# A change to a kernel

A Trainium2 kernel in raw Bass. Each change is traced through the code before it is run; then its result is given, and at the end why.

## The inputs

The reference program's inputs, by name, type and shape:

~~~text
L0_attn_inputs: float32 [4, 1024, 128]
L0_attn_nu_log: float32 [128]
L0_attn_theta_log: float32 [128]
L0_attn_B_re: float32 [128, 128]
L0_attn_B_im: float32 [128, 128]
L0_attn_C_re: float32 [128, 128]
L0_attn_C_im: float32 [128, 128]
L0_attn_D: float32 [128]
L0_attn_gamma_log: float32 [128]
L0_ffn_router_w: float32 [8, 128]
L0_ffn_router_b: float32 [8]
L0_ffn_w1: float32 [8, 1024, 128]
L0_ffn_b1: float32 [8, 1024]
L0_ffn_w2: float32 [8, 128, 512]
L0_ffn_b2: float32 [8, 128]
~~~

## The kernel

This version passes the check below. Parts that the changes do not touch are left out, as marked.

~~~python
from contextlib import ExitStack
import concourse.bass as bass
from concourse import mybir
FP32 = mybir.dt.float32
FP16 = mybir.dt.float16
I32 = mybir.dt.int32
ACT = mybir.ActivationFunctionType
ALU = mybir.AluOpType
AX = mybir.AxisListType.X
P = 128
BATCH, SEQ = 4, 1024
TOK = BATCH * SEQ
GT = SEQ // P
NE, HID, TOPK = 8, 512, 2
HB = HID // P
SLOT = 256
NTILE = TOPK * TOK // SLOT + NE - 1
REG = TOK + SLOT
ROWW = P + 2
WS = 16.0
OUTSIDE = 1 << 20
BIG = 3.0e38
TWO_PI = 6.283185307179586
PI = 3.14159274
LOG2_E, LN2_HIGH, LN2_LOW = 1.4426950408889634, 0.693359375, -2.12194440e-4
TWO_PI_PARTS = (6.28125, 0.0019350051879882812, 3.0199159819e-7)
EPS = 1e-5
BUFS = 2
STEP = 4
PEEL = 6
H0, H1 = 1, 1 + (NTILE - PEEL) // STEP
REST = PEEL + (H1 - H0) * STEP
HALF = SEQ // 2
CHUNK = 4
NC = SEQ // CHUNK
CQ = GT // CHUNK
TURNS = SEQ.bit_length() - 1
def macaron_block(nc, x, nu_log, theta_log, b_re, b_im, c_re_t, c_im_t, d_vec, gamma_log,
                  router_t, router_b, w1_t, b1_t, w2_t, b2, out):
    ctx = ExitStack()
    with ctx:
        def sb(name, shape, dt=FP32):
            return ctx.enter_context(nc.sbuf_tensor(name, shape, dt))
        def sem(name):
            return ctx.enter_context(nc.semaphore(name))
        rows_dram = [nc.dram_tensor(f"rows{f}", [NE * REG + SLOT, ROWW], FP32, kind="Internal").ap() for f in range(2)]
        y_dram = [nc.dram_tensor(f"y{f}", [TOPK * TOK, P], FP32, kind="Internal").ap() for f in range(2)]
        xres = sb("xres", [P, BATCH, GT, P])
        yin = sb("yin", [P, 2, TOPK, GT, P])
        xn = sb("xn", [P, 2, GT, P])
# ... lines 51 to 60 left out
        before = sb("before", [P, P], FP16)
# ... lines 62 to 138 left out
        bank = [ctx.enter_context(nc.psum_tensor(f"bank{i}", [P, 512], FP32)) for i in range(8)]
        up_ps, y_ps, t_ps = bank[0:4], bank[4:6], bank[6:8]
        rows16 = rows[:, :, :, :, 0:P].bitcast(FP16)
        xt16 = xt[:, :, :, 0:P].bitcast(FP16)
        logit_ps, rank_ps = bank[2], bank[3]
# ... lines 144 to 146 left out
        s_w = [sem(f"s_w{i}") for i in range(2)]
        s_pool = sem("s_pool")
        s_b2 = sem("s_b2")
        s_const = sem("s_const")
        s_wh = sem("s_wh")
        s_wl = sem("s_wl")
        s_b1u = sem("s_b1u")
        s_rstd = sem("s_rstd")
        s_xn = sem("s_xn")
        s_tr = sem("s_tr")
        s_xnt = sem("s_xnt")
        s_hi = sem("s_hi")
        s_low = sem("s_low")
        s_ypair = sem("s_ypair")
        s_logit = sem("s_logit")
        s_lg = sem("s_lg")
        s_dif = sem("s_dif")
        s_edif = sem("s_edif")
        s_oh = sem("s_oh")
        s_rank = sem("s_rank")
        s_slot = sem("s_slot")
        s_sent = sem("s_sent")
        s_cnt = sem("s_cnt")
        s_tab = sem("s_tab")
        s_pad = sem("s_pad")
# ... lines 172 to 177 left out
        s_up = [sem(f"s_up{j}") for j in range(HB)]
        s_gate = [sem(f"s_gate{j}") for j in range(HB)]
        s_act = [sem(f"s_act{j}") for j in range(HB)]
        s_acth = [sem(f"s_acth{i}") for i in range(2)]
        s_actl = [sem(f"s_actl{i}") for i in range(2)]
        s_down = sem("s_down")
        s_yout = sem("s_yout")
        s_ygo = sem("s_ygo")
        s_xgo = sem("s_xgo")
        s_ysent = [sem(f"s_ysent{i}") for i in range(STEP)]
        s_yin = [sem(f"s_yin{i}") for i in range(2)]
        s_x1 = sem("s_x1")
        s_row = sem("s_row")
        s_bpow = sem("s_bpow")
        s_btr = sem("s_btr")
        s_bt = sem("s_bt")
        s_bu = sem("s_bu")
        s_bud = sem("s_bud")
        s_prod = sem("s_prod")
        s_cx = sem("s_cx")
        s_x2 = sem("s_x2")
        s_x3 = sem("s_x3")
        s_out = sem("s_out")
        order = [("ffn", 0, g) for g in range(BATCH)]
        order += [("lru", 0, 0), ("lru", 0, 1)]
        for g in range(BATCH):
            order += [("ffn", 1, g)] + ([("lru", 0, g + 2)] if g + 2 < BATCH else [])
        number = {inst: n for n, inst in enumerate(order)}
        def xnt_of(n):
            kind, f, g = order[n]
            return g % 2 if kind == "lru" else 2
        def sent_before(f, tile):
            count = lambda n: (n - tile % STEP + STEP - 1) // STEP
            return f * count(NTILE) + count(tile)
        def wait(eng, semaphore, value):
            if not (isinstance(value, int) and value <= 0):
                eng.wait_ge(semaphore, value)
        def expert_tiles(eng, f, tile):
            def peeled(t):
                tile(t, t, lambda u: f * NTILE + t + u, lambda u, each: each * sent_before(f, t + u))
            for t in range(PEEL):
                peeled(t)
            with eng.Fori(H0, H1) as h:
                made = {}
                def value(step, const):
                    if (step, const) not in made:
                        made[step, const] = eng.snap(h * step + const)
                    return made[step, const]
                for t in range(PEEL, PEEL + STEP):
                    tile(t, value(STEP, t - STEP), lambda u: value(STEP, f * NTILE + t + u - STEP),
                         lambda u, each: value(each, each * (sent_before(f, t + u) - 1)))
            for t in range(REST, NTILE):
                peeled(t)
        block = ctx.enter_context(nc.Block())
        @block.sync
        def _(sp):
            small = [(rwt[:, :], router_t), (rbb[:, :], router_b.partition_broadcast(P)),
                     (b1g[:, :, :], b1_t), (b2b[:, 0, :], b2.partition_broadcast(2)),
                     (b_pow[:, 0, 0, :], b_re), (b_pow[:, 1, 0, :], b_im), (c_pow[:, 0, 0, :], c_re_t), (c_pow[:, 1, 0, :], c_im_t),
                     (vec[:, 0:1], nu_log), (vec[:, 1:2], theta_log), (vec[:, 3:4], d_vec), (vec[:, 2:3], gamma_log)]
            for g in range(BATCH):
                for c in range(2):
                    ts = slice(c * GT // 2, (c + 1) * GT // 2)
                    sp.dma_start(xres[:, g, ts, :], x[g].rearrange("(p t) d -> p t d", p=P)[:, ts, :])\
                        .then_inc(s_xin[g], 16)
                if g == 0:
                    for dst, src in small:
                        sp.dma_start(dst, src).then_inc(s_small, 16)
            for e in range(NE):
                if e >= 2:
                    sp.wait_ge(s_wl, 2 * (e - 1))
                sp.dma_start(wst[:, e % 2, 0:2 * HID], w1_t[:, e, :]).then_inc(s_w[e % 2], 16)
                sp.dma_start(wst[:, e % 2, 2 * HID:], w2_t[:, e, :]).then_inc(s_w[e % 2], 16)
            for f in range(2):
                sp.wait_ge(s_tab, f + 1)
                for e in range(NE):
                    row0 = sp.value_load(pad_i[0:1, f, e:e + 1], min_val=0, max_val=NE * REG - SLOT)
                    sp.dma_start(rows_dram[f][bass.ds(row0, SLOT), :].rearrange("(p r) w -> p r w", r=2),
                                 padrow[:, :, :]).then_inc(s_pad, 16)
                sp.dma_start(rows_dram[f][NE * REG:NE * REG + SLOT, :].rearrange("(p r) w -> p r w", r=2),
                             padrow[:, :, :]).then_inc(s_pad, 16)
                sp.wait_ge(s_sent, 16 * TOPK * BATCH * GT * (f + 1))
                sp.wait_ge(s_pad, 16 * (NE + 1) * (f + 1))
                def load(t, s, n, dma):
                    row0 = sp.value_load(toff_i[0:1, f, bass.ds(s, 1)], min_val=0, max_val=NE * REG)
                    wait(sp, s_t, n(1 - STEP))
                    wait(sp, s_dest, n(1 - STEP))
                    sp.dma_start(xt[:, t % STEP, :, :],
                                 rows_dram[f][bass.ds(row0, SLOT), :].rearrange("(p r) w -> p r w", r=2))\
                        .then_inc(s_xt[t % STEP], 16)
                    expert = sp.value_load(tex_i[0:1, f, bass.ds(s, 1)], min_val=0, max_val=NE - 1)
                    wait(sp, s_act[HB - 1], n(1 - STEP))
                    sp.dma_start(bias[:, t % STEP, :].unsqueeze(1), b1g[:, bass.ds(expert, 1), :])\
                        .then_inc(s_bias[t % STEP], 16)
                sp.wait_ge(s_b1u, 1)
                expert_tiles(sp, f, load)
                for t in range(NTILE - STEP, NTILE):
                    sp.wait_ge(s_ysent[t % STEP], 32 * (sent_before(f, t) + 1))
                for g in range(BATCH):
                    n = f * BATCH + g
                    if n >= 2:
                        sp.wait_ge(s_x1, n - 1)
                    for k in range(TOPK):
                        sp.dma_start(yin[:, n % 2, k, :, :],
                                     y_dram[f].rearrange("(k b p t) d -> k b p t d", k=TOPK, b=BATCH, p=P)[k, g])\
                            .then_inc(s_yin[n % 2], 16)
            for g in range(BATCH):
                sp.wait_ge(s_x1, BATCH + g + 1)
                sp.dma_start(out[g].rearrange("(p t) d -> p t d", p=P), xres[:, g, :, :]).then_inc(s_out, 16)
            sp.wait_ge(s_out, 16 * BATCH)
        @block.gpsimd
        def _(pool):
            pool.memset(ident[:, :], 0.0).then_inc(s_pool, 1)
            pool.memset(before[:, :], 1.0).then_inc(s_pool, 1)
            pool.iota(rev_i[:, 0:NE], pattern=[[-1, NE]], base=NE, channel_multiplier=0).then_inc(s_pool, 1)
            pool.iota(rev_i[:, NE:2 * NE], pattern=[[REG, NE]], base=0, channel_multiplier=0).then_inc(s_pool, 1)
            pool.iota(rev_i[:, 2 * NE:], pattern=[[1, NTILE]], base=0, channel_multiplier=0).then_inc(s_pool, 1)
            pool.iota(dest_i[:, :, :, :], pattern=[[TOK, TOPK], [SEQ, BATCH], [1, GT]], base=0,
                      channel_multiplier=GT).then_inc(s_pool, 1)
            pool.wait_ge(s_pool, 2)
            pool.affine_select(out=ident[:, :], in_=ident[:, :], compare_op=ALU.not_equal, fill=1.0, base=0,
                               pattern=[[-1, P]], channel_multiplier=1).then_inc(s_pool, 1)
            pool.affine_select(out=before[:, :], in_=before[:, :], compare_op=ALU.is_gt, fill=0.0, base=0,
                               pattern=[[1, P]], channel_multiplier=-1).then_inc(s_pool, 1)
            pool.memset(ones16[:, :], 1.0).then_inc(s_pool, 1)
            for m in range(TURNS):
                ins = pool.memset(double[:, m:m + 1], float(1 << m))
            ins.then_inc(s_pool, 1)
            def send_rows(f, g):
                pool.wait_ge(s_slot, f * BATCH + g + 1)
                for k in range(TOPK):
                    if k > 0:
                        pool.wait_ge(s_row, f * BATCH + g + 1)
                    for t in range(GT):
                        pool.indirect_dma_start(
                            out=rows_dram[f], out_offset=bass.IndirectOffsetOnAxis(ap=slot_i[:, k, f, g, t:t + 1], axis=0),
                            in_=rows[:, k, g, t, :], in_offset=None).then_inc(s_sent, 16)
            last_row = pool.to_reg(TOPK * TOK - 1)
            def take_meta(t, n, dma):
                pool.wait_ge(s_xt[t % STEP], dma(STEP, 16))
                wait(pool, s_ysent[t % STEP], dma(0, 32))
                pool.sem_inc(s_xgo, 1)
                pool.tensor_copy(dest[:, t % STEP, :], xt[:, t % STEP, :, P])
                pool.tensor_copy(weight[:, t % STEP, :], xt[:, t % STEP, :, P + 1]).then_inc(s_dest, 1)
            def send_y(f, t, n):
                pool.wait_ge(s_yout, n(1))
                pool.sem_inc(s_ygo, 1)
                for r in range(2):
                    pool.indirect_dma_start(
                        out=y_dram[f],
                        out_offset=bass.IndirectOffsetOnAxis(ap=dest[:, t % STEP, r:r + 1], axis=0),
                        in_=yout[:, t % STEP, r, :], in_offset=None, bounds_check=last_row,
                        oob_is_err=False).then_inc(s_ysent[t % STEP], 16)
            def pair_outputs(f, g):
                n = f * BATCH + g
                pool.wait_ge(s_yin[n % 2], 16 * TOPK * (n // 2 + 1))
                pool.tensor_tensor(yin[:, n % 2, 0, :, :], yin[:, n % 2, 0, :, :], yin[:, n % 2, 1, :, :],
                                   ALU.add).then_inc(s_ypair, 1)
            for f in range(2):
                for g in range(BATCH):
                    send_rows(f, g)
                take_meta(0, lambda u: f * NTILE + u, lambda u, each: each * sent_before(f, u))
                def tile(t, s, n, dma):
                    if t + 1 < NTILE:
                        take_meta(t + 1, lambda u: n(u + 1), lambda u, each: dma(u + 1, each))
                    send_y(f, t, n)
                expert_tiles(pool, f, tile)
                for g in range(BATCH):
                    pair_outputs(f, g)
        @block.scalar
        def _(act_e):
            def normalise(n):
                kind, f, g = order[n]
                act_e.wait_ge(s_rstd, n + 1)
                if n >= 2:
                    act_e.wait_ge(s_tr, 2 * (n - 1))
                    kind2, f2, g2 = order[n - 2]
                    if kind2 == "ffn":
                        act_e.wait_ge(s_low, f2 * BATCH + g2 + 1)
                for t in range(GT):
                    ins = nc.scalar.activation(xn[:, n % 2, t, :], xres[:, g, t, :], ACT.Identity,
                                               scale=rstd[:, n % 2, t:t + 1], bias=shift[:, n % 2, t:t + 1])
                ins.then_inc(s_xn, 1)
            def transposed(n):
                kind, f, g = order[n]
                if kind == "ffn" and f * BATCH + g > 0:
                    act_e.wait_ge(s_logit, f * BATCH + g)
                if kind == "lru" and g >= 2:
                    act_e.wait_ge(s_cx, 2 * (g - 1))
                for c in range(2):
                    act_e.wait_ge(s_tr, 2 * n + c + 1)
                    nc.scalar.copy(xnt[:, xnt_of(n), c * HALF:(c + 1) * HALF], t_ps[c][:, :]).then_inc(s_xnt, 1)
            def high_part(f, g):
                n = number["ffn", f, g]
                act_e.wait_ge(s_xn, n + 1)
                if f > 0:
                    act_e.wait_ge(s_sent, 16 * TOPK * BATCH * GT)
                nc.scalar.copy(rows16[:, 0, g, :, 0:P], xn[:, n % 2, :, :]).then_inc(s_hi, 1)
            def second_row(f, g):
                act_e.wait_ge(s_low, f * BATCH + g + 1)
                nc.scalar.copy(rows16[:, 1, g, :, :], rows16[:, 0, g, :, :]).then_inc(s_row, 1)
            def exp_dif(f, g):
                q = f * BATCH + g
                act_e.wait_ge(s_dif, q + 1)
                nc.scalar.activation(edif[:, q % 2, :], dif[:, q % 2, :], ACT.Exp).then_inc(s_edif, 1)
            def weight_high(e):
                act_e.wait_ge(s_w[e % 2], 32 * (e // 2 + 1))
                nc.scalar.mul(w1h[:, e * 2 * HID:(e + 1) * 2 * HID], wst[:, e % 2, 0:2 * HID], WS).then_inc(s_wh, 1)
                nc.scalar.mul(w2h[:, e * HB * P:(e + 1) * HB * P], wst[:, e % 2, 2 * HID:], WS).then_inc(s_wh, 1)
            normalise(0)
            transposed(0)
            high_part(0, 0)
# ... lines 390 to 398 left out
            nc.scalar.mul(b2b[:, 1, :], b2b[:, 0, :], WS * WS).then_inc(s_b2, 1)
            act_e.wait_ge(s_b2, 1)
            nc.scalar.copy(b2h[:, 0, 0:NE * P], b2b[:, 1, :]).then_inc(s_b2, 1)
            act_e.wait_ge(s_b2, 2)
            nc.scalar.mul(b2h[:, 1, 0:NE * P], b2h[:, 0, 0:NE * P], ident[0:2, 0:1]).then_inc(s_b2, 1)
            def gates(t, j, n):
                act_e.wait_ge(s_up[j], n(1))
                nc.scalar.activation(gate[:, j, :], up_ps[j][:, 0:SLOT], ACT.Silu, scale=1.0 / WS,
                                     bias=bias[:, t % STEP, j:j + 1]).then_inc(s_gate[j], 1)
            def act_high(t, half, n):
                act_e.wait_ge(s_act[2 * half + 1], n(1))
                if half == 0:
                    wait(act_e, s_down, n(1 - BUFS))
                nc.scalar.copy(acth[:, t % BUFS, 2 * half:2 * half + 2, :],
                               act[:, 2 * half:2 * half + 2, :]).then_inc(s_acth[half], 1)
            def weighted(t, n, dma):
                act_e.wait_ge(s_dest, n(1))
                wait(act_e, s_ysent[t % STEP], dma(0, 32))
                act_e.wait_ge(s_down, n(1))
                for r in range(2):
                    ins = nc.scalar.mul(yout[:, t % STEP, r, :], y_ps[t % BUFS][:, r * P:(r + 1) * P],
                                        weight[:, t % STEP, r:r + 1])
                ins.then_inc(s_yout, 1)
            def tile(t, s, n, dma):
                act_e.wait_ge(s_bias[t % STEP], dma(STEP, 16))
                gates(t, 0, n)
                gates(t, 1, n)
                gates(t, 2, n)
                act_high(t, 0, n)
                gates(t, 3, n)
                act_high(t, 1, n)
                if t >= 1:
                    weighted(t - 1, lambda u: n(u - 1), lambda u, each: dma(u - 1, each))
            for f in range(2):
                if f > 0:
                    for i in range(2):
                        act_e.wait_ge(s_btr, i + 1)
                        nc.scalar.copy(bt_pow[:, i, :, :].rearrange("p k d -> p (k d)"), y_ps[i][:, :]).then_inc(s_bt, 1)
                    act_e.wait_ge(s_btr, 3)
                    nc.scalar.copy(k_lag[:, :, :].rearrange("p k d -> p (k d)"), up_ps[3][:, :]).then_inc(s_bt, 1)
                    for g in range(2):
                        normalise(number["lru", 0, g])
                        transposed(number["lru", 0, g])
                    for g in range(BATCH):
# ... lines 443 to 449 left out
                        second_row(1, g)
                act_e.wait_ge(s_tab, f + 1)
                expert_tiles(act_e, f, tile)
                t = NTILE - 1
                weighted(t, lambda u: f * NTILE + t + u, lambda u, each: each * sent_before(f, t + u))
        @block.vector
        def _(dve):
            count = [0]
            def link(ins):
                count[0] += 1
                ins.then_inc(s_chain, 1)
                dve.wait_ge(s_chain, count[0])
            V = nc.vector
            def over_e(a):
                return a.unsqueeze(2).to_broadcast([P, GT, NE])
            def over_t(a):
                return a.unsqueeze(1).to_broadcast([P, GT, NE])
            V.memset(ones8[:, :], 1.0)
            V.memset(seen[:, :, 0, :], 0.0)
            link(V.memset(padrow[:, :, :], 0.0))
            link(V.memset(padrow[:, :, P:P + 1], float(OUTSIDE)))
            dve.wait_ge(s_pool, 9)
            V.tensor_copy(ident16[:, :], ident[:, :]).then_inc(s_const, 1)
            link(V.tensor_copy(rev_f[:, :], rev_i[:, :]))
# ... lines 474 to 476 left out
                                        dest_i[:, k, g, :].unsqueeze(2))
            link(ins)
            def measure(n):
                kind, f, g = order[n]
                for t in range(GT):
                    ins = V.bn_stats(bn[:, t, :], xres[:, g, t, :])
                link(ins)
                for t in range(GT):
                    ins = V.bn_aggr(mv[:, n % 2, t, :], bn[:, t, :])
                link(ins)
            def scales(n, count):
                if n + count > 2:
                    dve.wait_ge(s_xn, n + count - 2)
                of = slice(n % 2, n % 2 + count)
                r, r_i, half_i = rstd[:, of, :], rstd[:, of, :].bitcast(I32), guess_i[:, of, :]
                v, square, minus_half_v = [newton[:, i, of, :] for i in range(3)]
                link(V.tensor_scalar(v, mv[:, of, :, 1], EPS, None, ALU.add))
                V.tensor_scalar(minus_half_v, v, -0.5, None, ALU.mult)
                link(V.tensor_scalar(half_i, v.bitcast(I32), 1, None, ALU.logical_shift_right))
                link(V.tensor_scalar(r_i, half_i, -1.0, float(0x5f3759df), ALU.mult, ALU.add))
                for _ in range(3):
                    link(V.tensor_tensor(square, r, r, ALU.mult))
                    link(V.tensor_tensor(square, square, minus_half_v, ALU.mult))
                    link(V.scalar_tensor_tensor(r, square, 1.5, r, ALU.add, ALU.mult))
                V.scalar_tensor_tensor(shift[:, of, :], mv[:, of, :, 0], -1.0, r, ALU.mult, ALU.mult)\
                    .then_inc(s_rstd, count)
            def statistics(n):
                measure(n)
                scales(n, 1)
            def row_parts(f, g):
                n = number["ffn", f, g]
                dve.wait_ge(s_hi, f * BATCH + g + 1)
                V.tensor_tensor(rows16[:, 0, g, :, P:2 * P], xn[:, n % 2, :, :], rows16[:, 0, g, :, 0:P],
                                ALU.subtract).then_inc(s_low, 1)
            def pick(o, m):
                link(V.tensor_reduce(m[:, :], lg[:, :, :], AX, ALU.max))
                link(V.tensor_tensor(tmp8[:, :, :], lg[:, :, :], over_e(m[:, :]), ALU.is_ge))
                link(V.tensor_tensor(tmp8[:, :, :], tmp8[:, :, :], over_t(rev_f[:, 0:NE]), ALU.mult))
                link(V.tensor_reduce(rr[:, :], tmp8[:, :, :], AX, ALU.max))
                link(V.tensor_tensor(o[:, :, :], tmp8[:, :, :], over_e(rr[:, :]), ALU.is_equal))
            def choose(f, g):
                q = f * BATCH + g
                dve.wait_ge(s_logit, q + 1)
                link(V.tensor_tensor(lg[:, :, :], logit_ps[:, 0:GT * NE].rearrange("p (t e) -> p t e", e=NE),
                                     over_t(rbb[:, :]), ALU.add))
                pick(oh1, m1)
                link(V.scalar_tensor_tensor(lg[:, :, :].rearrange("p t e -> p (t e)"),
                                            oh1[:, :, :].rearrange("p t e -> p (t e)"), -BIG,
                                            lg[:, :, :].rearrange("p t e -> p (t e)"), ALU.mult, ALU.add))
                pick(oh2, m2)
                V.tensor_tensor(dif[:, q % 2, :], m2[:, :], m1[:, :], ALU.subtract).then_inc(s_dif, 1)
                V.tensor_tensor(oh[:, q % 2, :, :], oh1[:, :, :], oh2[:, :, :], ALU.add).then_inc(s_oh, 1)
                dve.wait_ge(s_oh, q + 1)
                link(V.tensor_reduce(seen1[:, :], oh[:, q % 2, :, :].rearrange("p t e -> p e t"), AX, ALU.add))
                V.tensor_tensor(seen[:, f, g + 1, :], seen[:, f, g, :], seen1[:, :], ALU.add).then_inc(s_lg, 1)
            def weights_and_slots(f, g):
                q = f * BATCH + g
                dve.wait_ge(s_edif, q + 1)
                link(V.tensor_scalar(den[:, :], edif[:, q % 2, :], 1.0, 2.0 * WS * WS, ALU.add, ALU.mult))
                link(V.reciprocal(wk[:, 0, :], den[:, :]))
                link(V.tensor_tensor(wk[:, 1, :], wk[:, 0, :], edif[:, q % 2, :], ALU.mult))
                for k in range(TOPK):
                    link(V.tensor_copy(rows[:, k, g, :, P + 1:P + 2], wk[:, k, :].unsqueeze(2)))
                dve.wait_ge(s_rank, q + 1)
                link(V.tensor_tensor(slotf[:, :, :], rank_ps[:, 0:GT * NE].rearrange("p (t e) -> p t e", e=NE),
                                     over_t(rev_f[:, NE:2 * NE]), ALU.add))
                for k, o in enumerate((oh1, oh2)):
                    link(V.tensor_tensor(tmp8[:, :, :], slotf[:, :, :], o[:, :, :], ALU.mult))
                    link(V.tensor_reduce(slot1[:, :], tmp8[:, :, :], AX, ALU.add))
                    ins = V.tensor_copy(slot_i[:, k, f, g, :], slot1[:, :])
                    if k == 0:
                        link(ins)
                ins.then_inc(s_slot, 1)
            def tile_table(f):
                dve.wait_ge(s_cnt, f + 1)
                link(V.tensor_copy(cnt[:, :], rank_ps[:, 128:128 + NE]))
                link(V.tensor_scalar(cnt_i[:, :], cnt[:, :], float(SLOT - 1), None, ALU.add))
                link(V.tensor_scalar(cnt_i[:, :], cnt_i[:, :], SLOT.bit_length() - 1, None, ALU.logical_shift_right))
                link(V.tensor_copy(ntile[:, :], cnt_i[:, :]))
                link(V.tensor_tensor_scan(upto[:, :], ones8[:, :], ntile[:, :], 0.0, ALU.mult, ALU.add))
                link(V.tensor_tensor(pad_i[:, f, :], cnt[:, :], rev_f[:, NE:2 * NE], ALU.add))
                tiles = rev_f[:, 2 * NE:]
                def grid(a):
                    return a.unsqueeze(1).to_broadcast([P, NTILE, NE])
                link(V.tensor_tensor(ge_hi[:, :, :], tiles.unsqueeze(2).to_broadcast([P, NTILE, NE]),
                                     grid(upto[:, :]), ALU.is_ge))
                link(V.tensor_reduce(tex[:, :], ge_hi[:, :, :], AX, ALU.add))
                link(V.tensor_tensor(ntile[:, :], upto[:, :], ntile[:, :], ALU.subtract))
                link(V.tensor_tensor(ge_lo[:, :, :], tiles.unsqueeze(2).to_broadcast([P, NTILE, NE]),
                                     grid(ntile[:, :]), ALU.is_ge))
                link(V.tensor_tensor(ge_lo[:, :, :], ge_lo[:, :, :], ge_hi[:, :, :], ALU.subtract))
                link(V.scalar_tensor_tensor(base8[:, :], ntile[:, :], -float(SLOT), rev_f[:, NE:2 * NE],
                                            ALU.mult, ALU.add))
                link(V.tensor_tensor(ge_lo[:, :, :], ge_lo[:, :, :], grid(base8[:, :]), ALU.mult))
                link(V.tensor_reduce(toff[:, :], ge_lo[:, :, :], AX, ALU.add))
                link(V.scalar_tensor_tensor(toff[:, :], tiles, float(SLOT), toff[:, :], ALU.mult, ALU.add))
                unused = ge_hi[:, :, NE - 1]
                link(V.scalar_tensor_tensor(ge_lo[:, :, 0], tiles, -float(SLOT), unused, ALU.mult, ALU.mult))
                link(V.scalar_tensor_tensor(ge_lo[:, :, 0], unused, float(NE * REG), ge_lo[:, :, 0],
                                            ALU.mult, ALU.add))
                link(V.tensor_tensor(toff_i[:, f, :], toff[:, :], ge_lo[:, :, 0], ALU.add))
                V.tensor_scalar(tex_i[:, f, :], tex[:, :], float(NE - 1), None, ALU.min).then_inc(s_tab, 1)
                dve.wait_ge(s_tab, f + 1)
            def weight_low(e):
                for i, (hi, lo, a, b) in enumerate(((w1h, w1l, 0, 2 * HID), (w2h, w2l, 2 * HID, 2 * HID + HB * P))):
                    w = b - a
                    dve.wait_ge(s_wh, 2 * e + i + 1)
                    V.scalar_tensor_tensor(lo[:, e * w:(e + 1) * w], wst[:, e % 2, a:b], WS, hi[:, e * w:(e + 1) * w],
                                           ALU.mult, ALU.subtract).then_inc(s_wl, 1)
            def horner(acc, z, coefficients):
                link(V.tensor_scalar(acc, z, coefficients[0], None, ALU.mult))
                for c in coefficients[1:-1]:
                    link(V.scalar_tensor_tensor(acc, acc, c, z, ALU.add, ALU.mult))
                link(V.tensor_scalar(acc, acc, coefficients[-1], None, ALU.add))
# ... lines 591 to 606 left out
            def magnitudes():
                exponential(lam[:, 0:3], vec[:, 0:3], 3)
                link(V.tensor_scalar(lam[:, 0:1], lam[:, 0:1], -1.0, None, ALU.mult))
                exponential(radius[:, 0:1], lam[:, 0:1], 1)
                link(V.tensor_tensor(radius[:, 1:2], radius[:, 0:1], radius[:, 0:1], ALU.mult))
                link(V.tensor_tensor(radius[:, 2:3], radius[:, 1:2], radius[:, 1:2], ALU.mult))
                V.tensor_scalar(diag_d[:, :], ident[:, :], vec[:, 3:4], None, ALU.mult)
                for i in range(2):
                    V.tensor_scalar(b_pow[:, i, 0, :], b_pow[:, i, 0, :], lam[:, 2:3], None, ALU.mult)
                V.memset(states[:, :, :, 0:1], 0.0)
                link(V.tensor_scalar(c_pow[:, 1, 0, :], c_pow[:, 1, 0, :], -1.0, None, ALU.mult))
            def turns_of_angle():
                dve.wait_ge(s_pool, 10)
                link(V.tensor_scalar(angle, double[:, :], lam[:, 1:2], None, ALU.mult))
                link(V.tensor_scalar(turns_i[:, :], angle, 1.0 / TWO_PI, None, ALU.mult))
# ... lines 622 to 652 left out
            def power_matrices():
# ... lines 654 to 661 left out
                made = [(b_pow, k, ALU.subtract, ALU.add) for k in range(1, CHUNK)]
                made += [(c_pow, k, ALU.add, ALU.subtract) for k in range(1, CHUNK + 1)]
                for n, (m, k, _, _) in enumerate(made):
                    im = p_im[:, column[k]:column[k] + 1]
# ... lines 666 to 675 left out
            def turn_tables():
                V.memset(ctab[:, 0:1], 1.0)
                link(V.memset(stab[:, 0:1], 0.0))
                for m in range(NC.bit_length() - 1):
                    n, a = 1 << m, m + CHUNK.bit_length() - 1
                    c_n, s_n = c_all[:, a:a + 1], s_all[:, a:a + 1]
                    V.tensor_scalar(rot[0][:, 0:n], stab[:, 0:n], s_n, None, ALU.mult)
                    link(V.tensor_scalar(rot[1][:, 0:n], ctab[:, 0:n], s_n, None, ALU.mult))
                    V.scalar_tensor_tensor(ctab[:, n:2 * n], ctab[:, 0:n], c_n, rot[0][:, 0:n],
                                           ALU.mult, ALU.subtract)
                    link(V.scalar_tensor_tensor(stab[:, n:2 * n], stab[:, 0:n], c_n, rot[1][:, 0:n],
                                                ALU.mult, ALU.add))
            def add_outputs(f, g):
                n = f * BATCH + g
                dve.wait_ge(s_ypair, n + 1)
                V.tensor_tensor(xres[:, g, :, :], xres[:, g, :, :], yin[:, n % 2, 0, :, :], ALU.add).then_inc(s_x1, 1)
                dve.wait_ge(s_x1, n + 1)
            def recurrence(g):
                dve.wait_ge(s_bu, g + 1)
                w_re, w_im = [ps[:, 0:NC].rearrange("n (q p) -> n p q", q=CQ) for ps in up_ps[0:2]]
                by_chunk = lambda a: a.rearrange("n (p q) -> n p q", q=CQ)
                V.tensor_tensor(by_chunk(rot[0]), by_chunk(ctab[:, :]), w_re, ALU.mult)
                V.tensor_tensor(by_chunk(rot[1]), by_chunk(stab[:, :]), w_im, ALU.mult)
                V.tensor_tensor(by_chunk(rot[2]), by_chunk(ctab[:, :]), w_im, ALU.mult)
                V.tensor_tensor(by_chunk(rot[3]), by_chunk(stab[:, :]), w_re, ALU.mult).then_inc(s_bud, 1)
                dve.wait_ge(s_bud, g + 1)
                V.tensor_tensor(rot[0], rot[0], rot[1], ALU.add)
                link(V.tensor_tensor(rot[2], rot[2], rot[3], ALU.subtract))
                decay = radius[:, 2:3].to_broadcast([P, NC])
                V.tensor_tensor_scan(yre, decay, rot[0], 0.0, ALU.mult, ALU.add)
                link(V.tensor_tensor_scan(yim, decay, rot[2], 0.0, ALU.mult, ALU.add))
                for r, y, tab in zip(rot, (yre, yim, yre, yim), (ctab, stab, stab, ctab)):
                    ins = V.tensor_tensor(r, y, tab[:, :], ALU.mult)
                link(ins)
                if g >= 2:
                    dve.wait_ge(s_cx, 2 * (g - 1))
                V.tensor_tensor(states[:, g % 2, 0, 1:], rot[0], rot[1], ALU.subtract)
                V.tensor_tensor(states[:, g % 2, 1, 1:], rot[2], rot[3], ALU.add).then_inc(s_prod, 1)
                dve.wait_ge(s_prod, g + 1)
            def add_recurrence(g):
                for c in range(2):
                    dve.wait_ge(s_cx, 2 * g + c + 1)
                    sl = xres[:, g, 4 * c:4 * c + 4, :].rearrange("p t d -> p (t d)")
                    ins = V.tensor_tensor(sl, sl, y_ps[c][:, :], ALU.add)
                ins.then_inc(s_x2, 1)
                dve.wait_ge(s_x2, g + 1)
            def first_statistics(g):
                dve.wait_ge(s_xin[g], 32)
                statistics(g)
            first_statistics(0)
            dve.wait_ge(s_small, 16 * 12)
            V.tensor_scalar(b1g[:, :, HB:2 * HB], b1g[:, :, HB:2 * HB], WS, None, ALU.mult).then_inc(s_b1u, 1)
            for g in range(BATCH):
# ... lines 729 to 738 left out
            for e in (NE - 2, NE - 1):
                weight_low(e)
            dve.wait_ge(s_b2, 3)
            link(V.tensor_tensor(b2b[:, 0, :], b2b[:, 1, :], b2h[:, 0, 0:NE * P], ALU.subtract))
            V.scalar_tensor_tensor(b2p[:, :], b2b[:, 0, :], ident[0:2, 1:2], b2h[:, 1, 0:NE * P],
# ... lines 744 to 746 left out
            def take_tile(t, n):
                dve.wait_ge(s_t, n(1))
                V.tensor_copy(xt_t[:, t % BUFS, :, :].rearrange("p a s -> p (a s)"),
                              t16[t % BUFS][:, 0:2 * SLOT]).then_inc(s_xtt, 1)
            def activate(t, j, n):
                wait(dve, s_actl[j // 2], n(0))
                dve.wait_ge(s_gate[j], n(1))
                V.scalar_tensor_tensor(act[:, j, :], up_ps[j][:, SLOT:], bias[:, t % STEP, HB + j:HB + j + 1],
                                       gate[:, j, :], ALU.add, ALU.mult).then_inc(s_act[j], 1)
            def act_low(t, half, n):
                dve.wait_ge(s_acth[half], n(1))
                h2 = slice(2 * half, 2 * half + 2)
                V.tensor_tensor(actl[:, t % BUFS, h2, :], act[:, h2, :], acth[:, t % BUFS, h2, :],
                                ALU.subtract).then_inc(s_actl[half], 1)
            def tile(t, s, n, dma):
                if t < NTILE - 1:
                    take_tile(t + 1, lambda u: n(u + 1))
                for j in range(3):
                    activate(t, j, n)
                act_low(t, 0, n)
                activate(t, 3, n)
                act_low(t, 1, n)
            for f in range(2):
                if f > 0:
                    power_matrices()
                    turn_tables()
                    for g in range(2):
                        add_outputs(0, g)
                        statistics(number["lru", 0, g])
                    recurrence(0)
                    for g in range(BATCH):
                        ffn = number["ffn", 1, g]
                        if g == 0:
                            add_outputs(0, 2)
                            measure(ffn + 1)
                        add_recurrence(g)
                        measure(ffn)
                        scales(ffn, 2 if g + 2 < BATCH else 1)
                        if g > 0:
                            weights_and_slots(1, g - 1)
                        if g + 1 < BATCH:
                            recurrence(g + 1)
                        if g == 0:
                            add_outputs(0, 3)
                            measure(number["lru", 0, 3])
                        row_parts(1, g)
                        choose(1, g)
                    weights_and_slots(1, BATCH - 1)
                    tile_table(1)
                take_tile(0, lambda u: f * NTILE + u)
                expert_tiles(dve, f, tile)
            for g in range(BATCH):
                add_outputs(1, g)
        @block.tensor
        def _(pe):
            T = nc.tensor
            def transpose_rows(n):
                pe.wait_ge(s_xn, n + 1)
                for c in range(2):
                    if n >= 1:
                        pe.wait_ge(s_xnt, 2 * (n - 1) + c + 1)
                    for j in range(4):
                        ins = T.transpose(t_ps[c][:, j * P:(j + 1) * P], xn[:, n % 2, 4 * c + j, :], ident[:, :])
                    ins.then_inc(s_tr, 1)
            def logits(f, g):
                n, q = number["ffn", f, g], f * BATCH + g
                pe.wait_ge(s_xnt, 2 * n + 2)
                if q >= 1:
                    pe.wait_ge(s_oh, q)
                for t in range(GT):
                    ins = T.matmul(logit_ps[:, t * NE:(t + 1) * NE], xnt[:, 2, t * P:(t + 1) * P], rwt[:, :],
                                   start=True, stop=True)
                ins.then_inc(s_logit, 1)
            def rank(f, g):
                q = f * BATCH + g
                pe.wait_ge(s_oh, q + 1)
                if q >= 1:
                    pe.wait_ge(s_slot, q)
                ranks = rank_ps[:, 0:GT * NE].rearrange("p (t e) -> p t e", e=NE)
                T.matmul(ranks, before[:, :], oh[:, q % 2, :, :], start=True, stop=False)
# ... lines 827 to 832 left out
                if g == BATCH - 1:
                    pe.wait_ge(s_lg, q + 1)
                    pe.wait_ge(s_slot, q + 1)
                    T.matmul(rank_ps[:, 128:128 + NE], ones16[:, :], seen[:, f, BATCH, :],
                             start=True, stop=True).then_inc(s_cnt, 1)
            pe.wait_ge(s_const, 1)
            transpose_rows(0)
            pe.wait_ge(s_small, 16 * 12)
            for g in range(BATCH):
                logits(0, g)
# ... lines 843 to 845 left out
            def lru_matrices():
                pe.wait_ge(s_bpow, 1)
                pe.wait_ge(s_yout, NTILE)
                for i in range(2):
                    for k in range(CHUNK):
# ... lines 851 to 859 left out
            def bu(g):
                n = number["lru", 0, g]
                pe.wait_ge(s_xnt, 2 * n + 2)
                if g > 0:
                    pe.wait_ge(s_bud, g)
                tokens = xnt[:, xnt_of(n), :].rearrange("d (q j p) -> d j q p", q=CQ, j=CHUNK)
                for i in range(2):
                    for j in range(CHUNK):
                        ins = T.matmul(up_ps[i][:, 0:NC], bt_pow[:, i, CHUNK - 1 - j, :], tokens[:, j, :, :],
                                       start=(j == 0), stop=(j == CHUNK - 1))
                ins.then_inc(s_bu, 1)
            def cx(g, from_tokens):
                if from_tokens and g > 0:
                    pe.wait_ge(s_x2, g)
                if not from_tokens:
                    pe.wait_ge(s_prod, g + 1)
                for q in range(CQ):
                    for j in range(CHUNK):
# ... lines 878 to 890 left out
            def transpose_tile(t, n, landed):
                pe.wait_ge(s_xt[t % STEP], landed)
                for a in range(2):
                    for r in range(2):
                        ins = T.transpose(t16[t % BUFS][:, (2 * a + r) * P:(2 * a + r + 1) * P],
                                          xt16[:, t % STEP, r, a * P:(a + 1) * P], ident16[:, :])
                ins.then_inc(s_t, 1)
            def expert_of(f, s):
                return nc.values_load(tex_i[0:1, f, bass.ds(s, 1)], engines=[mybir.EngineType.PE], min_val=0,
                                      max_val=NE - 1,
                                      skip_runtime_bounds_check_because="VectorE made the table's experts: "
                                      "0 .. NE, and at most NE - 1")
            def up(e_reg, t, n):
                for j in range(HB):
                    for half in range(2):
                        at = pe.snap(e_reg * (2 * HID) + (half * HID + j * P))
                        if t == 0 and j == 0 and half == 0:
                            pe.wait_ge(s_xtt, n(1))
                        if half == 0:
                            wait(pe, s_act[j], n(0))
                        o = up_ps[j][:, half * SLOT:(half + 1) * SLOT]
                        T.matmul(o, w1h[:, bass.ds(at, P)], xt_t[:, t % BUFS, 0, :], start=True, stop=False)
# ... lines 913 to 915 left out
            def down(e_reg, t, n):
                at = [pe.snap(e_reg * (HB * P) + c * P) for c in range(HB)]
                bias_at = pe.snap(e_reg * P)
                pe.wait_ge(s_actl[1], n(1))
                for r in range(2):
                    o = y_ps[t % BUFS][:, r * P:(r + 1) * P]
# ... lines 922 to 929 left out
            def tile(f, t, s, n, dma, kept):
                if t < NTILE - 1:
                    transpose_tile(t + 1, lambda u: n(u + 1), dma(1 + STEP, 16))
                e_reg = expert_of(f, s)
                up(e_reg, t, n)
                if t >= 1:
                    last = kept["expert"] if t - 1 in kept else expert_of(f, s - 1)
                    down(last, t - 1, lambda u: n(u - 1))
                kept.clear()
                kept[t] = True
                kept["expert"] = e_reg
            for f in range(2):
                b = f * NTILE
                if f > 0:
                    lru_matrices()
                    transpose_rows(number["lru", 0, 0])
                    pe.wait_ge(s_bt, 2)
                    bu(0)
                    transpose_rows(number["lru", 0, 1])
                    pe.wait_ge(s_bt, 3)
                    cx(0, True)
                    cx(0, False)
# ... lines 952 to 962 left out
                else:
                    pe.wait_ge(s_wl, 2 * NE)
                    pe.wait_ge(s_b2, 4)
                pe.wait_ge(s_tab, f + 1)
                transpose_tile(0, lambda u: b + u, 16 * (sent_before(f, 0) + 1))
                kept = {}
                def run(t, s, n, dma):
                    if t in (PEEL, REST):
                        kept.clear()
                    tile(f, t, s, n, dma, kept)
# ... lines 973 to 990 left out
def kernel(**inputs):
# ... lines 992 to 997 left out
    for name, a in _laid_out(inputs):
        a = np.ascontiguousarray(a)
        arrays[f"in_{name}"] = a
        args.append(nc.dram_tensor(f"in_{name}", a.shape, mb.dt.from_np(a.dtype), kind="ExternalInput").ap())
    args.append(nc.dram_tensor("out_0", (BATCH, SEQ, P), mb.dt.float32, kind="ExternalOutput").ap())
# ... lines 1003 to 1006 left out
~~~

## The check

Each version is built for the chip and then run in the instruction-level simulator with its race detector on. The run must end, and the outputs must be finite and agree with the reference within bounds. A version can fail by a data race, a semaphore race, a deadlock, NaN or inf, wrong values, a read of memory that it has not written, or a refusal by the build. The simulator fills memory that was never written with NaN and refuses most reads of bytes that still belong to an earlier tile. The race detector takes semaphore waits and drains, with what follows from them, as order. Queue order serves between TensorE's matmuls and transposes, except in the row-tile case below; on another engine it does not order a compute instruction's write after an earlier compute instruction's read, whatever the distance. It also counts as data races, when nothing orders them, two engines on one PSUM bank and 32-partition quadrant, reads included; two matmuls from different row tiles of one tiling mode into one bank and quadrant; and two Pool instructions in which different Q7 cores both read or both write the same 16 partitions, the cores being counted from each operand's start partition. A wait on an engine's compute instruction covers its earlier compute instructions. Most reads of SBUF or PSUM bytes last written under another tensor's name are refused, padding included.

## Change 1, to the kernel above

~~~diff
--- before.py
+++ after.py
@@ -156,7 +156,7 @@
         s_tr = sem("s_tr")
         s_xnt = sem("s_xnt")
         s_hi = sem("s_hi")
-        s_low = sem("s_low")
+        s_low = [sem(f"s_low{f}") for f in range(2)]
         s_ypair = sem("s_ypair")
         s_logit = sem("s_logit")
         s_lg = sem("s_lg")
@@ -187,6 +187,7 @@
         s_ysent = [sem(f"s_ysent{i}") for i in range(STEP)]
         s_yin = [sem(f"s_yin{i}") for i in range(2)]
         s_x1 = sem("s_x1")
+        s_x1_pool = sem("s_x1_pool")
         s_row = sem("s_row")
         s_bpow = sem("s_bpow")
         s_btr = sem("s_btr")
@@ -209,6 +210,10 @@
         def sent_before(f, tile):
             count = lambda n: (n - tile % STEP + STEP - 1) // STEP
             return f * count(NTILE) + count(tile)
+        def added(n):
+            if 0 < n < BATCH:
+                return s_x1_pool, n
+            return s_x1, 1 if n == 0 else n - BATCH + 2
         def wait(eng, semaphore, value):
             if not (isinstance(value, int) and value <= 0):
                 eng.wait_ge(semaphore, value)
@@ -276,13 +281,13 @@
                 for g in range(BATCH):
                     n = f * BATCH + g
                     if n >= 2:
-                        sp.wait_ge(s_x1, n - 1)
+                        sp.wait_ge(*added(n - 2))
                     for k in range(TOPK):
                         sp.dma_start(yin[:, n % 2, k, :, :],
                                      y_dram[f].rearrange("(k b p t) d -> k b p t d", k=TOPK, b=BATCH, p=P)[k, g])\
                             .then_inc(s_yin[n % 2], 16)
             for g in range(BATCH):
-                sp.wait_ge(s_x1, BATCH + g + 1)
+                sp.wait_ge(*added(BATCH + g))
                 sp.dma_start(out[g].rearrange("(p t) d -> p t d", p=P), xres[:, g, :, :]).then_inc(s_out, 16)
             sp.wait_ge(s_out, 16 * BATCH)
         @block.gpsimd
@@ -304,6 +309,7 @@
                 ins = pool.memset(double[:, m:m + 1], float(1 << m))
             ins.then_inc(s_pool, 1)
             def send_rows(f, g):
+                pool.wait_ge(s_low[f], g + 1)
                 pool.wait_ge(s_slot, f * BATCH + g + 1)
                 for k in range(TOPK):
                     if k > 0:
@@ -333,8 +339,20 @@
                 pool.wait_ge(s_yin[n % 2], 16 * TOPK * (n // 2 + 1))
                 pool.tensor_tensor(yin[:, n % 2, 0, :, :], yin[:, n % 2, 0, :, :], yin[:, n % 2, 1, :, :],
                                    ALU.add).then_inc(s_ypair, 1)
+            def add_outputs(f, g):
+                n = f * BATCH + g
+                pool.wait_ge(s_ypair, n + 1)
+                pool.tensor_tensor(xres[:, g, :, :], xres[:, g, :, :], yin[:, n % 2, 0, :, :], ALU.add)\
+                    .then_inc(s_x1_pool, 1)
+            def row_parts(f, g):
+                n = number["ffn", f, g]
+                pool.wait_ge(s_hi, f * BATCH + g + 1)
+                pool.tensor_tensor(rows16[:, 0, g, :, P:2 * P], xn[:, n % 2, :, :], rows16[:, 0, g, :, 0:P],
+                                   ALU.subtract).then_inc(s_low[f], 1)
             for f in range(2):
                 for g in range(BATCH):
+                    if f > 0:
+                        row_parts(f, g)
                     send_rows(f, g)
                 take_meta(0, lambda u: f * NTILE + u, lambda u, each: each * sent_before(f, u))
                 def tile(t, s, n, dma):
@@ -344,6 +362,8 @@
                 expert_tiles(pool, f, tile)
                 for g in range(BATCH):
                     pair_outputs(f, g)
+                    if f == 0 and g > 0:
+                        add_outputs(f, g)
         @block.scalar
         def _(act_e):
             def normalise(n):
@@ -353,11 +373,12 @@
                     act_e.wait_ge(s_tr, 2 * (n - 1))
                     kind2, f2, g2 = order[n - 2]
                     if kind2 == "ffn":
-                        act_e.wait_ge(s_low, f2 * BATCH + g2 + 1)
+                        act_e.wait_ge(s_low[f2], g2 + 1)
                 for t in range(GT):
                     ins = nc.scalar.activation(xn[:, n % 2, t, :], xres[:, g, t, :], ACT.Identity,
                                                scale=rstd[:, n % 2, t:t + 1], bias=shift[:, n % 2, t:t + 1])
-                ins.then_inc(s_xn, 1)
+                    if t % 4 == 3:
+                        ins.then_inc(s_xn, 1)
             def transposed(n):
                 kind, f, g = order[n]
                 if kind == "ffn" and f * BATCH + g > 0:
@@ -369,12 +390,12 @@
                     nc.scalar.copy(xnt[:, xnt_of(n), c * HALF:(c + 1) * HALF], t_ps[c][:, :]).then_inc(s_xnt, 1)
             def high_part(f, g):
                 n = number["ffn", f, g]
-                act_e.wait_ge(s_xn, n + 1)
+                act_e.wait_ge(s_xn, 2 * n + 2)
                 if f > 0:
                     act_e.wait_ge(s_sent, 16 * TOPK * BATCH * GT)
                 nc.scalar.copy(rows16[:, 0, g, :, 0:P], xn[:, n % 2, :, :]).then_inc(s_hi, 1)
             def second_row(f, g):
-                act_e.wait_ge(s_low, f * BATCH + g + 1)
+                act_e.wait_ge(s_low[f], g + 1)
                 nc.scalar.copy(rows16[:, 1, g, :, :], rows16[:, 0, g, :, :]).then_inc(s_row, 1)
             def exp_dif(f, g):
                 q = f * BATCH + g
@@ -486,7 +507,7 @@
                 link(ins)
             def scales(n, count):
                 if n + count > 2:
-                    dve.wait_ge(s_xn, n + count - 2)
+                    dve.wait_ge(s_xn, 2 * (n + count - 2))
                 of = slice(n % 2, n % 2 + count)
                 r, r_i, half_i = rstd[:, of, :], rstd[:, of, :].bitcast(I32), guess_i[:, of, :]
                 v, square, minus_half_v = [newton[:, i, of, :] for i in range(3)]
@@ -507,7 +528,7 @@
                 n = number["ffn", f, g]
                 dve.wait_ge(s_hi, f * BATCH + g + 1)
                 V.tensor_tensor(rows16[:, 0, g, :, P:2 * P], xn[:, n % 2, :, :], rows16[:, 0, g, :, 0:P],
-                                ALU.subtract).then_inc(s_low, 1)
+                                ALU.subtract).then_inc(s_low[f], 1)
             def pick(o, m):
                 link(V.tensor_reduce(m[:, :], lg[:, :, :], AX, ALU.max))
                 link(V.tensor_tensor(tmp8[:, :, :], lg[:, :, :], over_e(m[:, :]), ALU.is_ge))
@@ -687,9 +708,12 @@
                                                 ALU.mult, ALU.add))
             def add_outputs(f, g):
                 n = f * BATCH + g
+                if f == 0 and g > 0:
+                    dve.wait_ge(*added(n))
+                    return
                 dve.wait_ge(s_ypair, n + 1)
                 V.tensor_tensor(xres[:, g, :, :], xres[:, g, :, :], yin[:, n % 2, 0, :, :], ALU.add).then_inc(s_x1, 1)
-                dve.wait_ge(s_x1, n + 1)
+                dve.wait_ge(*added(n))
             def recurrence(g):
                 dve.wait_ge(s_bu, g + 1)
                 w_re, w_im = [ps[:, 0:NC].rearrange("n (q p) -> n p q", q=CQ) for ps in up_ps[0:2]]
@@ -773,12 +797,11 @@
                     for g in range(2):
                         add_outputs(0, g)
                         statistics(number["lru", 0, g])
+                    add_outputs(0, 2)
+                    measure(number["lru", 0, 2])
                     recurrence(0)
                     for g in range(BATCH):
                         ffn = number["ffn", 1, g]
-                        if g == 0:
-                            add_outputs(0, 2)
-                            measure(ffn + 1)
                         add_recurrence(g)
                         measure(ffn)
                         scales(ffn, 2 if g + 2 < BATCH else 1)
@@ -789,7 +812,6 @@
                         if g == 0:
                             add_outputs(0, 3)
                             measure(number["lru", 0, 3])
-                        row_parts(1, g)
                         choose(1, g)
                     weights_and_slots(1, BATCH - 1)
                     tile_table(1)
@@ -801,8 +823,8 @@
         def _(pe):
             T = nc.tensor
             def transpose_rows(n):
-                pe.wait_ge(s_xn, n + 1)
                 for c in range(2):
+                    pe.wait_ge(s_xn, 2 * n + c + 1)
                     if n >= 1:
                         pe.wait_ge(s_xnt, 2 * (n - 1) + c + 1)
                     for j in range(4):
~~~

### Trace

1. Hunks in order.
 - `s_low` becomes a list indexed by `f`.
 - A new semaphore `s_x1_pool`, and a helper `added(n)` returning a semaphore and a value.
 - SP: the `yin` reload and the `out` store wait through `added`.
 - Pool: `send_rows` gains a wait on `s_low[f]`. `add_outputs` (xres, yin) and `row_parts` (rows16, xn) are new, called for f=0, g=1..3 and for f=1.
 - ACT: `normalise` increments `s_xn` at t=3 and t=7. `high_part`, `second_row` and `normalise` have new wait values.
 - DVE: `scales` waits on a doubled `s_xn`. `row_parts` increments `s_low[f]`, and its f=1 call is gone. `add_outputs` for f=0, g>0 only waits. `add_outputs(0, 2)` and its measure move before `recurrence(0)`.
 - PE: `transpose_rows` waits on `s_xn` once per half.

2. Table of `added`: n=0 gives (s_x1, 1). n=1,2,3 gives (s_x1_pool, 1,2,3). n=4..7 gives (s_x1, 2..5). DVE increments `s_x1` at n=0,4,5,6,7, reaching 1..5 in that order. Pool increments `s_x1_pool` at n=1,2,3. Each semaphore has one incrementing engine, and the values agree.

3. SP reload of `yin[:, n % 2]`: n=2 waits s_x1≥1, n=3 pool≥1, n=4 pool≥2, n=5 pool≥3, n=6 s_x1≥2, n=7 s_x1≥3. Each names the add that read the same half two instances earlier, and that add itself waited for `s_ypair`, so the k=1 read by `pair_outputs` is over as well. The stores wait for s_x1≥2..5, which is right for g=0..3.

4. Can Pool and DVE block each other over `yin`? Pool runs pair 0, pair 1, add 1, pair 2, add 2, pair 3, add 3. Pair 2 needs load 2, which needs DVE's add 0, which needs s_ypair≥1 from pair 0. Pair 3 needs load 3, which needs Pool's add 1, earlier on Pool. DVE now waits for pool≥2 before `recurrence(0)`, and none of these Pool steps waits for a recurrence. No cycle.

5. Pool's write of `xres[:, g]`, g=1..3: earlier readers are `bn_stats` on DVE and `normalise(g)` on ACT. Is Pool ordered after both? Its `send_rows(0, g)` waits `s_low[0]`≥g+1. That is DVE's `row_parts(0, g)`, which waited for `s_hi` from ACT's `high_part`, after `normalise(g)`. DVE had also waited `s_xin[g]`≥32 before its statistics. Both readers and the load are covered. The reader afterwards, `measure`, follows `dve.wait_ge(*added(n))`. ACT reads only after `s_rstd`.

6. Pool read after write: add n reads what pair n wrote, behind `pool.wait_ge(s_ypair, n + 1)`. All operands start at partition 0, so each Q7 core keeps its own partitions. Pair 3 writes `yin[:, 1, 0]`, which add 1 read on the same engine. Queue order does not serve here, but the path add 1, s_x1_pool, SP load 3, s_yin, pair 3 does.

7. Operands: both new Pool instructions take SBUF only. `row_parts` has fp32 `xn`, fp16 `rows16` in and fp16 out, over [P, GT, P]. The Trainium skill's GPSIMD page says the ordinary elementwise path computes in fp32, so the subtraction keeps its meaning; the output columns P:2P do not overlap the input columns 0:P.

8. `s_xn`: instance n brings it to 2n+1 at t=3 and 2n+2 at t=7. PE with c=0 reads tiles 0..3 behind 2n+1, and c=1 reads tiles 4..7 behind 2n+2. `high_part` waits 2n+2. `scales(6, 2)` waits 12 (instances 0..5), `scales(8, 2)` 16 (0..7), `scales(10, 1)` 18 (0..8), `scales(11, 1)` 20 (0..9). Each covers the last reader of the `rstd` and `shift` halves being rewritten. ACT's writes of tiles 4..7 beside PE's reads of 0..3 touch different bytes.

9. `xn` reuse: ffn instances of f=1 are 6, 8, 10, 11, and lru 2, 3 are 7 and 9. `normalise(8)` waits s_low[1]≥1 and `normalise(10)` waits s_low[1]≥2, matching Pool's reads of `xn[:, 0]`. `normalise(11)` follows instance 9, an lru, which only PE reads. `normalise(4)` and `normalise(5)` wait s_low[0]≥3 and ≥4. Each `s_low` list entry has one engine incrementing it.

10. Pool alternates `row_parts(1, g)` with `send_rows(1, g)`, which stalls for s_slot≥5+g. Could that slot need `row_parts(1, g+1)`? Slots for g=0 come in DVE's trip 1, after `scales(8, 2)`, which needs instances up to 7; neither 6 nor 7 needs `s_low[1]`. Slots for g=1 come in trip 2, needing instance 8, whose `s_low[1]`≥1 is already given. Slots for g=2 come in trip 3, needing instances up to 10. Instance 10 needs ≥2, given once slot 0's sends have been issued. ACT's `second_row(1, g)` waits for `row_parts(1, g)`, which needs slots g-1 from DVE's trip g. The transposes and activations for that come ahead in the printed dependencies. Lines 443-449 and 952-962, the exact ACT and PE interleaving, are left out; no printed wait closes a loop.

11. Rows buffer in f=1: Pool's write to the low half waits `s_hi`, and `high_part` waited for all f=0 sends in `s_sent`. ACT's earlier `second_row(0, g)` reads precede `high_part`, so they are covered. The DMAs of `send_rows(1, g)` wait `s_low[1]`, then `s_slot`, and `s_row` for k=1.

12. The removed DVE wait on `s_hi` in f=1: did it protect the write of column P+1 in `weights_and_slots(1, g)` from f=0 sends still reading it? Another path exists. SP waits `s_sent` before any tile load, then s_xt, PE's `s_t`, and DVE's `take_tile(0)` in f=0. The column is safe. `choose(1, g)` still has its `s_logit` wait.

13. The moved `measure(7)` writes `mv[:, 1]`, last read by the final unlinked `shift` instruction of `scales(5)`. DVE queue order does not protect a write after a read. The first half of `measure` ends in `link(ins)` on `bn_stats`, and a wait on that covers the earlier `shift` instruction before `bn_aggr` writes. `scales(6, 2)` then finds instance 7 in half 1 and instance 6 in half 0. `measure(9)` comes only after that.

14. Weighing: no fault was found. The riskiest new access is Pool's in-place add into `xres[:, g]`; before it, `pool.wait_ge(s_low[f], g + 1)` closes it, and after it `dve.wait_ge(*added(n))`. The remaining risk is the ACT and PE ordering in the lines left out. The forecast is that the version passes.

Verdict before the run: it passes the check (chance of passing: 89 in 100).

### Result

The version passed the check.

## Why change 1 passed

A near version failed with a semaphore race:

~~~text
SemaphoreRace: Pool (I-1530) increments semaphore 169:s_x1 from 1 to 2 and is not ordered after SP (I-616)'s wait for it >= 1, which can be met by DVE (I-3600) (incremented it to 1) and also by this update: on hardware the wait may pass after either.
~~~

From that version to this one (the hunks that bear on the fault; 5 others are left out):

~~~diff
--- before.py
+++ after.py
@@ -188,4 +188,5 @@
         s_yin = [sem(f"s_yin{i}") for i in range(2)]
         s_x1 = sem("s_x1")
+        s_x1_pool = sem("s_x1_pool")
         s_row = sem("s_row")
         s_bpow = sem("s_bpow")
@@ -210,4 +211,8 @@
             count = lambda n: (n - tile % STEP + STEP - 1) // STEP
             return f * count(NTILE) + count(tile)
+        def added(n):
+            if 0 < n < BATCH:
+                return s_x1_pool, n
+            return s_x1, 1 if n == 0 else n - BATCH + 2
         def wait(eng, semaphore, value):
             if not (isinstance(value, int) and value <= 0):
@@ -277,5 +282,5 @@
                     n = f * BATCH + g
                     if n >= 2:
-                        sp.wait_ge(s_x1, n - 1)
+                        sp.wait_ge(*added(n - 2))
                     for k in range(TOPK):
                         sp.dma_start(yin[:, n % 2, k, :, :],
@@ -283,5 +288,5 @@
                             .then_inc(s_yin[n % 2], 16)
             for g in range(BATCH):
-                sp.wait_ge(s_x1, BATCH + g + 1)
+                sp.wait_ge(*added(BATCH + g))
                 sp.dma_start(out[g].rearrange("(p t) d -> p t d", p=P), xres[:, g, :, :]).then_inc(s_out, 16)
             sp.wait_ge(s_out, 16 * BATCH)
@@ -339,10 +344,10 @@
                 pool.wait_ge(s_ypair, n + 1)
                 pool.tensor_tensor(xres[:, g, :, :], xres[:, g, :, :], yin[:, n % 2, 0, :, :], ALU.add)\
-                    .then_inc(s_x1, 1)
+                    .then_inc(s_x1_pool, 1)
             def row_parts(f, g):
                 n = number["ffn", f, g]
                 pool.wait_ge(s_hi, f * BATCH + g + 1)
                 pool.tensor_tensor(rows16[:, 0, g, :, P:2 * P], xn[:, n % 2, :, :], rows16[:, 0, g, :, 0:P],
-                                   ALU.subtract).then_inc(s_low, 1)
+                                   ALU.subtract).then_inc(s_low[f], 1)
             for f in range(2):
                 for g in range(BATCH):
@@ -705,9 +710,9 @@
                 n = f * BATCH + g
                 if f == 0 and g > 0:
-                    dve.wait_ge(s_x1, n + 1)
+                    dve.wait_ge(*added(n))
                     return
                 dve.wait_ge(s_ypair, n + 1)
                 V.tensor_tensor(xres[:, g, :, :], xres[:, g, :, :], yin[:, n % 2, 0, :, :], ALU.add).then_inc(s_x1, 1)
-                dve.wait_ge(s_x1, n + 1)
+                dve.wait_ge(*added(n))
             def recurrence(g):
                 dve.wait_ge(s_bu, g + 1)
~~~

Moving some adds to Pool could most easily have broken the meaning of `s_x1`. DVE still does the add for g=0 of f=0, while Pool does g=1 to 3. SP reloads `yin[:, 0]` for n=2 only after DVE's first add has read it.

The near version let both engines increment `s_x1`, and SP waited for `s_x1` ≥ 1. Pool's add 1 waits for `s_ypair` ≥ 2, and neither DVE's add 0 nor SP's wait precedes it. The value 1 could therefore come from Pool while DVE still reads the half. The message names this: Pool (I-1530) takes `s_x1` from 1 to 2, not ordered after SP (I-616)'s wait, which DVE (I-3600) was meant to meet. That rule comes from the message.

Here Pool increments `s_x1_pool` and DVE increments `s_x1`. `added(n)` sends every wait to the right one: n=0 to (`s_x1`, 1), n=1..3 to (`s_x1_pool`, 1..3), n=4..7 to (`s_x1`, 2..5). `sp.wait_ge(*added(n - 2))` thus names exactly the add that last read that half.

`s_low` is split in the same way, DVE for f=0 and Pool for f=1. No message names it, and whether it would race unsplit is not run.

The trace in hindsight. The forecast was right. Step 2 decided it: it counted `s_x1` to 5 on DVE and `s_x1_pool` to 3 on Pool, "Each semaphore has one incrementing engine". Step 3 matched the six SP reload waits to the adds they need. The trace did not spell out how a shared `s_x1` would fail, but its reason is the one that prevents it. Steps 5, 10 and 11 lean partly on left-out lines: the f=0 calls of `row_parts` and `second_row`, and the ACT and PE order in f=1, which step 10 admits. The pass settles, for the simulator, that no cycle or race arises there; the chip is not run.

To carry over. When part of a series of increments moves to another engine, check each wait on that semaphore for an increment from the other engine that could meet it early; here one semaphore per engine, with every wait value recounted, kept it sound.
